# A change to a kernel

A Trainium2 kernel in Tile for eight cores. Each change is traced through the code before it is run; then its result is given, and at the end why.

## The inputs

From the reference program:

~~~python
kernel_name = 'mk_flamingo_gated_d1_seqx_r4_0554d2'
~~~

The reference program's inputs, by name, type and shape, before any split over the cores:

~~~text
x: bfloat16 [8, 256, 256]
ctx_768: bfloat16 [8, 120, 192]
g_xattn: bfloat16 [1]
g_ffn: bfloat16 [1]
L0_xattn_Wq: bfloat16 [256, 512]
L0_xattn_Wk: bfloat16 [192, 512]
L0_xattn_Wv: bfloat16 [192, 512]
L0_xattn_Wout: bfloat16 [512, 256]
L0_xattn_bout: bfloat16 [256]
L0_ffn_gate_w: bfloat16 [256, 8]
L0_ffn_w_gate: bfloat16 [8, 256, 512]
L0_ffn_w_up: bfloat16 [8, 256, 512]
L0_ffn_w_down: bfloat16 [8, 512, 256]
L0_ffn_ws_gate: bfloat16 [256, 512]
L0_ffn_ws_up: bfloat16 [256, 512]
L0_ffn_ws_down: bfloat16 [512, 256]
~~~

## The kernel

This version passes the check below.

~~~python
import concourse.bass as bass
from concourse import mybir
from concourse.libnrt import PhysicalAddress, get_dma_mask_from_physical, logical_to_physical_core_id
from concourse.masks import make_identity
F32 = mybir.dt.float32
BF16 = mybir.dt.bfloat16
ACT = mybir.ActivationFunctionType
ALU = mybir.AluOpType
AX = mybir.AxisListType
HEADS = 8
NCTX = 120
LN_EPS = 1e-5
TOPK_EPS = 1e-20
CAP = 128
def input_shard_spec():
    cores = ("core_a", "core_b", "hbm")
    return {"x": (cores, None, None), "ctx_768": (cores, None, None)}
def kernel(tc, ins, outs):
    nc = tc.nc
    out = outs[0]
    x = ins["x"]
    ctx = ins["ctx_768"]
    from contextlib import ExitStack
    with ExitStack() as es:
        cp = es.enter_context(tc.sbuf_pool(name="const", bufs=1))
        wp = es.enter_context(tc.sbuf_pool(name="work", bufs=1))
        hp = es.enter_context(tc.sbuf_pool(name="hid", bufs=6))
        pp = es.enter_context(tc.psum_pool(name="ps", bufs=6))
        rp = es.enter_context(tc.sbuf_pool(name="rest", bufs=1))
        yp = es.enter_context(tc.psum_pool(name="yps", bufs=1))
        def bank(dt=F32):
            n = 512 if dt == F32 else 1024
            return pp.tile([128, n], dt, name="bank", tag="bank")
        xs = cp.tile([128, 2, 256], BF16, name="xs")
        nc.sync.dma_start(out=xs[:], in_=x[0].rearrange("(p t) h -> p t h", t=2))
        cs = cp.tile([NCTX, 192], BF16, name="cs")
        nc.scalar.dma_start(out=cs[:], in_=ctx[0])
        wk = cp.tile([96, 2, 512], BF16, name="wk")
        nc.sync.dma_start(out=wk[:], in_=ins["L0_xattn_Wk"].rearrange("(p c) n -> p c n", c=2))
        wq = cp.tile([128, 2, 512], BF16, name="wq")
        nc.scalar.dma_start(out=wq[:], in_=ins["L0_xattn_Wq"].rearrange("(p c) n -> p c n", c=2))
        nc.scalar.preload_act_table_set("natural_log_exp_and_others")
        wo = cp.tile([128, 4, 256], BF16, name="wo")
        nc.sync.dma_start(out=wo[:], in_=ins["L0_xattn_Wout"].rearrange("(k p) n -> p k n", p=128))
        gx = cp.tile([128, 2], BF16, name="gx")
        nc.sync.dma_start(out=gx[:, 0:1], in_=ins["g_xattn"][:].partition_broadcast(128))
        nc.sync.dma_start(out=gx[:, 1:2], in_=ins["g_ffn"][:].partition_broadcast(128))
        wv = cp.tile([96, 2, 512], BF16, name="wv")
        nc.sync.dma_start(out=wv[:], in_=ins["L0_xattn_Wv"].rearrange("(p c) n -> p c n", c=2))
        gw = cp.tile([128, 2, 8], BF16, name="gw")
        nc.sync.dma_start(out=gw[:], in_=ins["L0_ffn_gate_w"].rearrange("(p c) e -> p c e", c=2))
        WG, WU, WD = [None] * 9, [None] * 9, [None] * 9
        def shared_in(dst, src, c, n, name):
            dst[0] = cp.tile([128, c, n], BF16, name=name)
            return dst[0], ins[src].rearrange("(p c) n -> p c n", c=c)
        def experts_in(dst, src, c, n, lo, hi):
            tile = cp.tile([128, hi - lo, c, n], BF16, name=f"{src}{lo}")
            for e in range(lo, hi):
                dst[e + 1] = tile[:, e - lo]
            nc.sync.dma_start(out=tile[:], in_=ins[src][lo:hi].rearrange("e (p c) n -> p e c n", c=c))
        for dst, src in ((WG, "L0_ffn_ws_gate"), (WU, "L0_ffn_ws_up")):
            t_, i_ = shared_in(dst, src, 2, 512, src)
            nc.sync.dma_start(out=t_[:], in_=i_)
        bo = cp.tile([1, 256], BF16, name="bo")
        nc.sync.dma_start(out=bo[:], in_=ins["L0_xattn_bout"][:].unsqueeze(0))
        boT = cp.tile([128, 2], BF16, name="boT")
        nc.sync.dma_start(out=boT[:], in_=ins["L0_xattn_bout"].rearrange("(p c) -> p c", c=2))
        experts_in(WG, "L0_ffn_w_gate", 2, 512, 0, 4)
        experts_in(WU, "L0_ffn_w_up", 2, 512, 0, 4)
        experts_in(WD, "L0_ffn_w_down", 4, 256, 0, 4)
        for lo in (4, 6):
            experts_in(WG, "L0_ffn_w_gate", 2, 512, lo, lo + 2)
            experts_in(WU, "L0_ffn_w_up", 2, 512, lo, lo + 2)
        td, di = shared_in(WD, "L0_ffn_ws_down", 4, 256, "wd0")
        nc.sync.dma_start(out=td[:, 0:2], in_=di[:, 0:2])
        experts_in(WD, "L0_ffn_w_down", 4, 256, 4, 6)
        experts_in(WD, "L0_ffn_w_down", 4, 256, 6, 8)
        nc.sync.dma_start(out=td[:, 2:4], in_=di[:, 2:4])
        order = es.enter_context(ExitStack())
        order.enter_context(
            tc.manual_schedule(
                engines={mybir.EngineType.PE, mybir.EngineType.Activation, mybir.EngineType.DVE, mybir.EngineType.Pool}
            )
        )
        ident = cp.tile([128, 128], BF16, name="ident")
        make_identity(nc, ident[:])
        ones = cp.tile([128, 128], BF16, name="ones")
        nc.vector.memset(ones[:], 1.0)
        eps = cp.tile([128, 1], F32, name="eps")
        nc.vector.memset(eps[:], LN_EPS)
        kbd = cp.tile([128, 4, 2, NCTX], BF16, name="kbd")
        nc.vector.memset(kbd[:], 0.0)
        vx = cp.tile([NCTX, 8, 65], BF16, name="vx")
        nc.vector.memset(vx[:, :, 64:65], 1.0)
        upper = cp.tile([128, 128], BF16, name="upper")
        nc.gpsimd.memset(upper[:], 1.0)
        nc.gpsimd.affine_select(
            out=upper[:], in_=upper[:], compare_op=ALU.is_gt, fill=0.0, base=0, pattern=[[1, 128]], channel_multiplier=-1
        )
        ioti = cp.tile([128, 256], mybir.dt.int32, name="ioti")
        nc.gpsimd.iota(ioti[:], pattern=[[1, 256]], base=1, channel_multiplier=0)
        iot = cp.tile([128, 256], BF16, name="iot")
        nc.gpsimd.tensor_copy(iot[:], ioti[:])
        every = cp.tile([128, 7, 2, 256], BF16, name="every")
        nc.gpsimd.memset(every[:], 0.0)
        ioth = cp.tile([128, 512], mybir.dt.float16, name="ioth")
        nc.gpsimd.iota(ioth[:], pattern=[[1, 512]], base=1, channel_multiplier=0, allow_small_or_imprecise_dtypes=True)
        yoP = cp.tile([128, 2, 640], BF16, name="yoP")
        nc.gpsimd.memset(yoP[:], 0.0)
        ones8 = cp.tile([128, 8], F32, name="ones8")
        nc.gpsimd.memset(ones8[:], 1.0)
        offx = wp.tile([128, 9], F32, name="offx")
        nc.gpsimd.memset(offx[:], 0.0)
        spare = yp.tile([128, 512], F32, name="spare", tag="yb0")
        def warm(n):
            for _ in range(n):
                nc.tensor.matmul(spare[:, 0:128], ones[:], ones[:], start=True, stop=True, skip_group_check=True)
        warm(19)
        st1 = wp.tile([128, 2, 6], F32, name="st1")
        mv1 = wp.tile([128, 2, 2], F32, name="mv1")
        rs1 = wp.tile([128, 2], F32, name="rs1")
        xn = wp.tile([128, 2, 256], BF16, name="xn")
        for t in range(2):
            nc.vector.bn_stats(out=st1[:, t, :], in_=xs[:, t, :])
            nc.vector.bn_aggr(out=mv1[:, t, :], in_=st1[:, t, :])
            nc.scalar.activation(rs1[:, t : t + 1], mv1[:, t, 1:2], ACT.Ln, bias=eps[:])
            nc.scalar.activation(rs1[:, t : t + 1], rs1[:, t : t + 1], ACT.Exp, scale=-0.5)
        pxr = bank(BF16)[:, 0:512].rearrange("p (c n) -> p c n", c=2)
        for t in range(2):
            for c in range(2):
                nc.tensor.transpose(pxr[:, c, t * 128 : (t + 1) * 128], xs[:, t, c::2], ident[:])
        pc = bank(BF16)
        pcv = pc[:96, 0:240].rearrange("p (c n) -> p c n", c=2)
        for c in range(2):
            nc.tensor.transpose(pcv[:, c, :], cs[:, c::2], ident[:NCTX, :NCTX])
        cT = cp.tile([96, 2, NCTX], BF16, name="cT")
        nc.vector.tensor_copy(cT[:], pcv)
        def normalize(t):
            nc.vector.tensor_scalar(
                xn[:, t, :], xs[:, t, :], mv1[:, t, 0:1], rs1[:, t : t + 1], ALU.subtract, ALU.mult
            )
        normalize(0)
        xsT = wp.tile([128, 2, 256], BF16, name="xsT")
        nc.vector.tensor_copy(xsT[:, 0, :], pxr[:, 0, :])
        nc.scalar.copy(xsT[:, 1, :], pxr[:, 1, :])
        normalize(1)
        tgc = wp.tile([128, 2], F32, name="tgc")
        tg2 = cp.tile([128, 2], F32, name="tg2")
        tgb = cp.tile([128, 256], BF16, name="tgb")
        nc.gpsimd.memset(tgb[:], 0.0)
        tgbT = wp.tile([128, 2], BF16, name="tgbT")
        warm(3)
        pks = [bank(), bank()]
        def keys(m):
            pkv = pks[m // 2][:, 0:240].rearrange("p (m n) -> p m n", m=2)
            for c in range(2):
                nc.tensor.matmul(pkv[:, m % 2, :], wk[:, c, m * 128 : (m + 1) * 128], cT[:, c, :], start=(c == 0), stop=(c == 1))
        def kcopy_half(m2, a, eng):
            pkv = pks[m2][:, 0:240].rearrange("p (m n) -> p m n", m=2)
            eng(kbd[64 * a : 64 * a + 64, 2 * m2 : 2 * m2 + 2, a, :], pkv[64 * a : 64 * a + 64])
        xT = wp.tile([128, 2, 256], BF16, name="xT")
        def x_t(t):
            ps = bank(BF16)
            for c in range(2):
                nc.tensor.transpose(ps[:, c * 128 : (c + 1) * 128], xn[:, t, c::2], ident[:])
            nc.vector.tensor_copy(xT[:, :, t * 128 : (t + 1) * 128], ps[:, 0:256].rearrange("p (c n) -> p c n", c=2))
        keys(0)
        keys(1)
        kcopy_half(0, 0, nc.scalar.copy)
        kcopy_half(0, 1, nc.scalar.copy)
        x_t(0)
        keys(2)
        keys(3)
        nc.vector.tensor_scalar(tgc[:], gx[:], 30.0, -30.0, ALU.min, ALU.max)
        nc.scalar.activation(tgc[:], tgc[:], ACT.Exp, scale=2.0)
        x_t(1)
        kcopy_half(1, 0, nc.scalar.copy)
        kcopy_half(1, 1, nc.vector.tensor_copy)
        nc.vector.tensor_scalar(tgc[:], tgc[:], 1.0, None, ALU.add)
        nc.vector.reciprocal(tgc[:], tgc[:])
        nc.vector.tensor_scalar(tg2[:], tgc[:], -2.0, 1.0, ALU.mult, ALU.add)
        qT = wp.tile([128, 4, 256], BF16, name="qT")
        def queries(t):
            ps = bank()
            for k in range(4):
                for c in range(2):
                    nc.tensor.matmul(
                        ps[:, k * 128 : (k + 1) * 128], wq[:, c, k * 128 : (k + 1) * 128], xT[:, c, t * 128 : (t + 1) * 128],
                        start=(c == 0), stop=(c == 1),
                    )
            return ps
        def query_copy(t, ps):
            for g in range(2):
                nc.scalar.mul(
                    qT[:, 2 * g : 2 * g + 2, t * 128 : (t + 1) * 128],
                    ps[:, g * 256 : (g + 1) * 256].rearrange("p (m n) -> p m n", m=2), 0.125,
                )
        woT = wp.tile([128, 2, 512], BF16, name="woT")
        wot = yp.tile([128, 1024], BF16, name="wot", tag="yb1")[:].rearrange("p (c n) -> p c n", c=2)
        def wout_t(c):
            for k in range(4):
                nc.tensor.transpose(wot[:, c, k * 128 : (k + 1) * 128], wo[:, k, c::2], ident[:])
            nc.scalar.copy(woT[:, c, :], wot[:, c, :])
        pq0 = queries(0)
        query_copy(0, pq0)
        pq1 = queries(1)
        negm = wp.tile([128, 2, 8], BF16, name="negm")
        eT = wp.tile([NCTX, 2, 8, 128], BF16, name="eT")
        att = wp.tile([128, 2, 512], BF16, name="att")
        rsum = wp.tile([128, 2, 8], F32, name="rsum")
        aT = wp.tile([128, 2, 4, 128], BF16, name="aT")
        pst, pav, pat = {}, {}, {}
        def maxes(t, g):
            psim = bank()
            for pr in range(2):
                k = g * 2 + pr
                nc.tensor.matmul(
                    psim[:, pr * 240 : (pr + 1) * 240], qT[:, k, t * 128 : (t + 1) * 128],
                    kbd[:, k].rearrange("p a n -> p (a n)"), start=True, stop=True,
                )
            nc.vector.tensor_reduce(
                out=negm[:, t, g * 4 : g * 4 + 4], in_=psim[:, 0:480].rearrange("p (h n) -> p h n", h=4),
                axis=AX.X, op=ALU.max, negate=True,
            )
        def sims(t, g):
            pst[t, g] = bank()
            for j in range(4):
                k, a = g * 2 + j // 2, j % 2
                nc.tensor.matmul(
                    pst[t, g][:NCTX, j * 128 : (j + 1) * 128], kbd[:, k, a, :], qT[:, k, t * 128 : (t + 1) * 128],
                    start=(j == 0), stop=False, skip_group_check=True,
                )
        def exps(t, g):
            for j in range(4):
                h = g * 4 + j
                nc.tensor.matmul(
                    pst[t, g][:NCTX, j * 128 : (j + 1) * 128], negm[:, t, h : h + 1].to_broadcast([128, NCTX]), ident[:],
                    start=False, stop=(j == 3), skip_group_check=True,
                )
            nc.scalar.activation(
                eT[:, t, g * 4 : g * 4 + 4, :], pst[t, g][:NCTX, :].rearrange("p (h n) -> p h n", h=4), ACT.Exp
            )
        def av(t, g):
            pav[t, g] = bank()
            for j in range(4):
                h = g * 4 + j
                nc.tensor.matmul(pav[t, g][:, j * 65 : (j + 1) * 65], eT[:, t, h, :], vx[:, h, :], start=True, stop=True)
        def norm(t, g):
            v = pav[t, g][:, 0:260].rearrange("p (h d) -> p h d", h=4)
            r = rsum[:, t, g * 4 : g * 4 + 4]
            nc.vector.reciprocal(r, v[:, :, 64])
            nc.vector.tensor_tensor(
                att[:, t, g * 256 : (g + 1) * 256].rearrange("p (h d) -> p h d", h=4),
                v[:, :, 0:64], r.unsqueeze(2).to_broadcast([128, 4, 64]), ALU.mult,
            )
        def att_t(t, g):
            pat[t, g] = bank(BF16)
            for k in range(2):
                kk = 2 * g + k
                nc.tensor.transpose(pat[t, g][:, k * 128 : (k + 1) * 128], att[:, t, kk * 128 : (kk + 1) * 128], ident[:])
        def att_copy(t, g, eng):
            eng(aT[:, t, 2 * g : 2 * g + 2, :], pat[t, g][:, 0:256].rearrange("p (k n) -> p k n", k=2))
        def wout(t, g):
            for k in range(2 * g, 2 * g + 2):
                nc.tensor.matmul(
                    po[t][:, 0:256], aT[:, t, k, :], wo[:, k, :], start=False, stop=(k == 3), skip_group_check=True
                )
        gws = wp.tile([128, 2, 8], F32, name="gws")
        gwc = wp.tile([128, 2, 2, 8], BF16, name="gwc")
        wps = wp.tile([128, 4, 8], F32, name="wps")
        wpr = wp.tile([128, 4, 2, 8], BF16, name="wpr")
        def high_low(dst, src, eng):
            eng.tensor_copy(dst[:, :, 0, :], src)
            eng.tensor_tensor(dst[:, :, 1, :], src, dst[:, :, 0, :], ALU.subtract)
        def flat(v):
            return v.rearrange("p a e -> p (a e)")
        def centre():
            ps = bank()
            for c in range(2):
                nc.tensor.matmul(ps[:, 0:8], ones[:], gw[:, c, :], start=(c == 0), stop=(c == 1))
            nc.vector.scalar_tensor_tensor(
                gws[:], ps[:, 0:8].unsqueeze(1).to_broadcast([128, 2, 8]), -1.0 / 256.0, gw[:], ALU.mult, ALU.add
            )
            high_low(gwc, gws[:], nc.gpsimd)
        lg = {}
        def wprime():
            ps = bank()[:, 0:64].rearrange("p (k n) -> p k n", k=4)
            for k in range(4):
                for c in range(2):
                    nc.tensor.matmul(
                        ps[:, k, :], woT[:, c, k * 128 : (k + 1) * 128], flat(gwc[:, c]), start=(c == 0), stop=(c == 1)
                    )
            nc.vector.tensor_reduce(
                out=wps[:], in_=ps.rearrange("p k (a e) -> p k e a", a=2), axis=AX.X, op=ALU.add
            )
            high_low(wpr, wps[:], nc.vector)
        def logits_x():
            lg["ps"] = bank()[:, 0:32].rearrange("p (t n) -> p t n", t=2)
            for c in range(2):
                nc.tensor.matmul(
                    lg["ps"], tgbT[:, c : c + 1].to_broadcast([128, 128]),
                    flat(gwc[:, c]).unsqueeze(1).to_broadcast([128, 2, 16]), start=(c == 0), stop=False, skip_group_check=True,
                )
            for t in range(2):
                for c in range(2):
                    nc.tensor.matmul(
                        lg["ps"][:, t, :], xsT[:, c, t * 128 : (t + 1) * 128], flat(gwc[:, c]),
                        start=False, stop=False, skip_group_check=True,
                    )
        def logits_a(t, g):
            for k in range(2 * g, 2 * g + 2):
                nc.tensor.matmul(
                    lg["ps"][:, t, :], aT[:, t, k, :], flat(wpr[:, k]), start=False, stop=(k == 3), skip_group_check=True
                )
        def residual(dst, t, start):
            nc.tensor.matmul(dst, ident[:], xs[:, t, :], start=start, stop=False, skip_group_check=True)
            nc.tensor.matmul(dst, ones[:], tgb[:], start=False, stop=False, skip_group_check=True)
        maxes(0, 0)
        query_copy(1, pq1)
        maxes(0, 1)
        wout_t(0)
        pv = bank()
        for c in range(2):
            nc.tensor.matmul(pv[:NCTX, :], cT[:, c, :], wv[:, c, :], start=(c == 0), stop=(c == 1))
        nc.scalar.activation(
            vx[:, :, 0:64], pv[:NCTX, :].rearrange("p (h d) -> p h d", h=8), ACT.Copy, scale=tg2[:NCTX, 0:1]
        )
        nc.gpsimd.tensor_scalar(tgb[0:1, :], bo[:], tg2[0:1, 0:1], None, ALU.mult)
        nc.gpsimd.tensor_scalar(tgbT[:], boT[:], tg2[:, 0:1], None, ALU.mult)
        maxes(1, 0)
        sims(0, 0)
        exps(0, 0)
        maxes(1, 1)
        sims(0, 1)
        exps(0, 1)
        sims(1, 0)
        exps(1, 0)
        sims(1, 1)
        av(0, 0)
        exps(1, 1)
        av(0, 1)
        norm(0, 0)
        wout_t(1)
        po = [yp.tile([128, 512], F32, name=f"po{t}", tag=f"yb{t}") for t in range(2)]
        centre()
        norm(0, 1)
        av(1, 0)
        att_t(0, 0)
        residual(po[0][:, 0:256], 0, True)
        att_copy(0, 0, nc.scalar.copy)
        norm(1, 0)
        att_t(0, 1)
        att_copy(0, 1, nc.scalar.copy)
        av(1, 1)
        norm(1, 1)
        wprime()
        wout(0, 0)
        att_t(1, 0)
        att_copy(1, 0, nc.scalar.copy)
        wout(0, 1)
        logits_x()
        residual(po[1][:, 0:256], 1, True)
        att_t(1, 1)
        att_copy(1, 1, nc.scalar.copy)
        logits_a(0, 0)
        logits_a(0, 1)
        wout(1, 0)
        logits_a(1, 0)
        logits_a(1, 1)
        wout(1, 1)
        x2 = wp.tile([128, 2, 256], BF16, name="x2")
        st2 = wp.tile([128, 2, 6], F32, name="st2")
        mv2 = wp.tile([128, 2, 2], F32, name="mv2")
        rs2 = wp.tile([128, 2], F32, name="rs2")
        hrs = wp.tile([128, 2], F32, name="hrs")
        nmr = wp.tile([128, 2], F32, name="nmr")
        x2T = wp.tile([128, 2, 256], BF16, name="x2T")
        def stats2(t):
            nc.vector.bn_stats(out=st2[:, t, :], in_=po[t][:, 0:256])
            nc.vector.bn_aggr(out=mv2[:, t, :], in_=st2[:, t, :])
        def rstd2(t):
            nc.scalar.activation(rs2[:, t : t + 1], mv2[:, t, 1:2], ACT.Ln, bias=eps[:])
            nc.scalar.activation(rs2[:, t : t + 1], rs2[:, t : t + 1], ACT.Exp, scale=-0.5)
        def transposed(src, t, dst, eng):
            ps = bank(BF16)
            for c in range(2):
                nc.tensor.transpose(ps[:, c * 128 : (c + 1) * 128], src[:, t, c::2], ident[:])
            eng(dst[:, :, t * 128 : (t + 1) * 128], ps[:, 0:256].rearrange("p (c n) -> p c n", c=2))
        y = bank()[:].rearrange("p (t n) -> p t n", t=2)
        def again(t, steps):
            terms = [(ident[:], xs[:, t, :]), (ones[:], tgb[:])] + [(aT[:, t, k, :], wo[:, k, :]) for k in range(4)]
            for i in steps:
                nc.tensor.matmul(
                    y[:, t, :], *terms[i], start=(t == 0 and i == 0), stop=False, skip_group_check=True
                )
        def negmean(t):
            nc.vector.scalar_tensor_tensor(nmr[:, t : t + 1], mv2[:, t, 0:1], -1.0, rs2[:, t : t + 1], ALU.mult, ALU.mult)
        def second_norm(t):
            nc.scalar.activation(
                x2[:, t, :], po[t][:, 0:256], ACT.Identity, bias=nmr[:, t : t + 1], scale=rs2[:, t : t + 1]
            )
        lgs = wp.tile([128, 2, 8], F32, name="lgs")
        mx = wp.tile([128, 2, 8], F32, name="mx")
        mr = wp.tile([128, 2, 8], F32, name="mr")
        mask = wp.tile([128, 2, 8], BF16, name="mask")
        again(0, range(6))
        stats2(0)
        rstd2(0)
        nc.vector.tensor_reduce(out=lgs[:], in_=lg["ps"].rearrange("p t (a e) -> p t e a", a=2), axis=AX.X, op=ALU.add)
        negmean(0)
        second_norm(0)
        for t in range(2):
            nc.vector.max(out=mx[:, t, :], in_=lgs[:, t, :])
        stats2(1)
        rstd2(1)
        nc.vector.memset(mx[:, :, 2:8], 3.0e38)
        for t in range(2):
            nc.vector.match_replace(out=mr[:, t, :], in_to_replace=mx[:, t, :], in_values=lgs[:, t, :], imm_value=-3.0e38)
        nc.vector.tensor_tensor(mask[:], mr[:], lgs[:], ALU.not_equal)
        negmean(1)
        second_norm(1)
        dl = wp.tile([128, 2, 8], F32, name="dl")
        ppos = bank()
        pposv = ppos[:, 0:16].rearrange("p (t e) -> p t e", t=2)
        for t in range(2):
            nc.tensor.matmul(ppos[:, 32:40], ones[:], mask[:, t, :], start=(t == 0), stop=(t == 1))
        nc.tensor.matmul(pposv[:, 0, :], upper[:], mask[:, 0, :], start=True, stop=True)
        nc.tensor.matmul(pposv[:, 1, :], ones[:], mask[:, 0, :], start=True, stop=False)
        nc.tensor.matmul(pposv[:, 1, :], upper[:], mask[:, 1, :], start=False, stop=True)
        again(1, range(2))
        slot = wp.tile([128, 2, 8], F32, name="slot")
        nc.vector.scalar_tensor_tensor(slot[:], pposv, 1.0, mask[:], ALU.add, ALU.mult)
        cnt = wp.tile([1, 8], mybir.dt.int32, name="cnt")
        nc.vector.tensor_scalar(cnt[:], ppos[0:1, 32:40], float(CAP), 1.0, ALU.min, ALU.max)
        tot = wp.tile([1, 9], mybir.dt.int32, name="tot")
        G = cp.tile([128, 8, 2, CAP], BF16, name="G")
        def onehot(e, eng=nc.vector):
            for t in range(2):
                eng.tensor_scalar(G[:, e, t, :], iot[:, 0:CAP], slot[:, t, e : e + 1], None, ALU.is_equal)
        onehot(0)
        transposed(x2, 0, x2T, nc.vector.tensor_copy)
        transposed(x2, 1, x2T, nc.vector.tensor_copy)
        nc.vector.tensor_tensor(dl[:], lgs[:], mx[:, :, 0:1].to_broadcast([128, 2, 8]), ALU.subtract)
        nc.vector.scalar_tensor_tensor(
            dl[:], dl[:], 0.5, rs2[:].unsqueeze(2).to_broadcast([128, 2, 8]), ALU.mult, ALU.mult
        )
        nc.vector.tensor_copy(tot[:, 0:8], ppos[0:1, 32:40])
        nc.vector.tensor_tensor_scan(offx[:, 1:9], ones8[:], ppos[:, 32:40], 0.0, ALU.mult, ALU.add)
        oint = wp.tile([1, 8], mybir.dt.int32, name="oint")
        nc.vector.tensor_copy(oint[:], offx[0:1, 0:8])
        nc.vector.tensor_reduce(out=tot[:, 8:9], in_=ppos[0:1, 32:40], axis=AX.X, op=ALU.max)
        xgp = bank()
        gbank, ubank = [bank(), bank()], [bank(), bank()]
        sp = yp.tile([128, 512], F32, name="sp", tag="yb0")
        yop = yp.tile([128, 512], F32, name="yop", tag="yb1")
        sgs, hids = {}, {}
        def activate(key, b):
            sgs[key] = hp.tile([128, 512], BF16, name="sg", tag="sg")
            nc.scalar.activation(sgs[key][:], gbank[b][:], ACT.Silu)
        def product(key, b):
            hids[key] = hp.tile([128, 512], BF16, name="hd", tag="hd")
            nc.vector.tensor_tensor(hids[key][:], ubank[b][:], sgs[key][:], ALU.mult)
        def shared_product(key, b, half):
            if half == 0:
                hids[key] = wp.tile([128, 512], BF16, name=f"hd_{key}")
            o = slice(half * 256, (half + 1) * 256)
            nc.vector.scalar_tensor_tensor(
                hids[key][:, o], ubank[b][:, o], tg2[:, 1:2], sgs[key][:, o], ALU.mult, ALU.mult
            )
        def shared_mm(half, ps, w):
            for j in range(2):
                for c in range(2):
                    nc.tensor.matmul(
                        ps[:, j * 256 : (j + 1) * 256], w[:, c, half * 2 + j :: 4], x2T[:, c, :], start=(c == 0), stop=(c == 1)
                    )
        xgs = {}
        def load_widths():
            _, ns = nc.values_load_multi_w_load_instructions(
                cnt[0:1, 0:8], engines=[mybir.EngineType.PE], min_val=1, max_val=CAP,
                skip_runtime_bounds_check_because="cnt is clamped to 1 .. CAP when it is written",
            )
            regs = [nc.tensor.shape_register(e) for e in range(8)]
            for e in range(0, 8, 4):
                nc.tensor.move_shape(regs[e : e + 4], [[(1, n)] for n in ns[e : e + 4]])
            return regs
        def gather(e, dynamic=True):
            for c in range(2):
                for t in range(2):
                    o, r = xgp[:, c * CAP : (c + 1) * CAP], G[:, e, t, :]
                    if dynamic:
                        o, r = o.shape_from_register(widths[e]), r.shape_from_register(widths[e])
                    nc.tensor.matmul(o, x2[:, t, c::2], r, start=(t == 0), stop=(t == 1), skip_group_check=True)
            xgs[e] = hp.tile([128, 2, CAP], BF16, name="xg", tag="xg")
            nc.scalar.copy(xgs[e][:], xgp[:, 0 : 2 * CAP].rearrange("p (c n) -> p c n", c=2))
        junk = wp.tile([128, 1], F32, name="junk")
        nc.scalar.activation(junk[:], x2[:, 1, 0:1], ACT.Silu)
        th = wp.tile([128, 2, 8], F32, name="th")
        nc.scalar.activation(th[:], dl[:], ACT.Tanh)
        gather(0, dynamic=False)
        onehot(1)
        onehot(2)
        for e in range(3, 7):
            onehot(e, nc.gpsimd)
        pd = wp.tile([128, 2, 8], F32, name="pd")
        pe_ = wp.tile([128, 2, 8], F32, name="pe")
        nc.vector.tensor_scalar(pd[:], th[:], -1.0, 1.0, ALU.mult, ALU.add)
        nc.vector.reciprocal(pd[:], pd[:])
        nc.vector.scalar_tensor_tensor(pe_[:], th[:], 1.0, pd[:], ALU.add, ALU.mult)
        shared_mm(0, gbank[0], WG[0])
        activate("s0", 0)
        shared_mm(0, ubank[0], WU[0])
        widths = load_widths()
        gather(1)
        shared_mm(1, gbank[1], WG[0])
        activate("s1", 1)
        shared_mm(1, ubank[1], WU[0])
        for half in range(2):
            shared_product("s0", 0, half)
        pm = wp.tile([128, 2, 8], F32, name="pm")
        ss = wp.tile([128, 2, 2], F32, name="ss")
        den = wp.tile([128, 2], F32, name="den")
        rd = wp.tile([128, 2], F32, name="rd")
        wt = wp.tile([128, 2, 8], F32, name="wt")
        nc.vector.tensor_tensor(pm[:], pe_[:], mask[:], ALU.mult)
        nc.vector.tensor_reduce(out=ss[:, 0, :], in_=pe_[:], axis=AX.X, op=ALU.add)
        for half in range(2):
            shared_product("s1", 1, half)
        nc.vector.tensor_reduce(out=ss[:, 1, :], in_=pm[:], axis=AX.X, op=ALU.add)
        nc.vector.scalar_tensor_tensor(den[:], ss[:, 0, :], TOPK_EPS, ss[:, 1, :], ALU.mult, ALU.add)
        def finish_weights():
            nc.vector.reciprocal(rd[:], den[:])
            nc.vector.scalar_tensor_tensor(
                wt[:], pm[:], tg2[:, 1:2], rd[:].unsqueeze(2).to_broadcast([128, 2, 8]), ALU.mult, ALU.mult
            )
        mk = wp.tile([128, 2, 8], F32, name="mk")
        psl = wp.tile([128, 2, 8], F32, name="psl")
        smx = wp.tile([128, 2, 8], F32, name="smx")
        wab = wp.tile([128, 2, 2], F32, name="wab")
        scr = wp.tile([128, 8], F32, name="scr")
        sg2 = wp.tile([128, 2, 2, 512], BF16, name="sg2")
        sgw = wp.tile([128, 2, 512], BF16, name="sgw")
        ssb = wp.tile([128, 4, 256], BF16, name="ssb")
        def packed_slots():
            nc.vector.scalar_tensor_tensor(mk[:], slot[:], float(CAP), mask[:], ALU.is_le, ALU.mult)
            nc.vector.tensor_tensor(psl[:], slot[:], offx[:, 0:8].unsqueeze(1).to_broadcast([128, 2, 8]), ALU.add)
            nc.vector.tensor_tensor(psl[:], psl[:], mk[:], ALU.mult)
            for t in range(2):
                nc.vector.max(out=smx[:, t, :], in_=psl[:, t, :])
            for t in range(2):
                for j in range(2):
                    nc.vector.scalar_tensor_tensor(
                        scr[:], psl[:, t, :], smx[:, t, j : j + 1], wt[:, t, :], ALU.is_equal, ALU.mult,
                        accum_out=wab[:, t, j : j + 1],
                    )
        def scatter_rows(t):
            for j in range(2):
                nc.vector.tensor_scalar(
                    sg2[:, t, j, :], ioth[:], smx[:, t, j : j + 1], wab[:, t, j : j + 1], ALU.is_equal, ALU.mult
                )
            nc.gpsimd.tensor_tensor(sgw[:, t, :], sg2[:, t, 0, :], sg2[:, t, 1, :], ALU.add)
        def scatter_weights():
            v = xgp[:].bitcast(BF16).rearrange("p (q n) -> p q n", q=4)
            for q in range(4):
                for t in range(2):
                    nc.tensor.transpose(v[:, q, t * 128 : (t + 1) * 128], sgw[:, t, q * 128 : (q + 1) * 128], ident[:])
            nc.vector.tensor_copy(ssb[:], v)
        def shared_down(half):
            hd = hids[f"s{half}"]
            for j in range(2):
                m = half * 2 + j
                for t in range(2):
                    nc.tensor.matmul(
                        y[:, t, :], hd[:, j * 256 + t * 128 : j * 256 + (t + 1) * 128], WD[0][:, m, :],
                        start=False, stop=False, skip_group_check=True,
                    )
        def gate_up(e):
            b = e % 2
            for ps, w in ((gbank[b], WG[e + 1]), (ubank[b], WU[e + 1])):
                for m in range(4):
                    for c in range(2):
                        nc.tensor.matmul(
                            ps[:, m * CAP : (m + 1) * CAP].shape_from_register(widths[e]), w[:, c, m::4],
                            xgs[e][:, c, :].shape_from_register(widths[e]),
                            start=(c == 0), stop=(c == 1), skip_group_check=True,
                        )
            activate(e, b)
        def down(e):
            o = yot[e % 2][:, 0 : 2 * CAP].rearrange("p (c n) -> p c n", c=2)
            for c in range(2):
                for m in range(4):
                    d, r = o[:, c, :], hids[e][:, m * CAP : (m + 1) * CAP]
                    if e >= 2:
                        d, r = d.shape_from_register(widths[e]), r.shape_from_register(widths[e])
                    nc.tensor.matmul(
                        d, WD[e + 1][:, m, c * 128 : (c + 1) * 128], r, start=(m == 0), stop=(m == 3), skip_group_check=True
                    )
            if e == 0:
                _, offs[:] = nc.values_load_multi_w_load_instructions(
                    oint[0:1, 0:8], engines=[mybir.EngineType.Activation], min_val=0, max_val=512,
                    skip_runtime_bounds_check_because="sums of counts, 512 in all",
                )
            nc.scalar.copy(yoP[:, :, bass.ds(offs[e], CAP)], o)
        offs = []
        yot = [sp, yop]
        yos = wp.tile([128, 4, 256], BF16, name="yos")
        def turn(q):
            ps = [gbank[0], ubank[0], gbank[1], ubank[1]][q][:].bitcast(BF16)
            for c in range(2):
                nc.tensor.transpose(ps[:, c * 128 : (c + 1) * 128], yoP[:, c, q * 128 : (q + 1) * 128], ident[:])
            (nc.scalar.copy if q % 2 == 0 else nc.vector.tensor_copy)(yos[:, q, :], ps[:, 0:256])
        def scatter(q):
            for t in range(2):
                nc.tensor.matmul(
                    y[:, t, :], ssb[:, q, t * 128 : (t + 1) * 128], yos[:, q, :], start=False, stop=(q == 3), skip_group_check=True
                )
        trio = [mybir.EngineType.PE, mybir.EngineType.Activation, mybir.EngineType.DVE]
        bounded = "counts of 256 tokens"
        for i in range(8):
            gate_up(i)
            if i + 2 < 8:
                gather(i + 2)
            if i == 0:
                again(1, range(2, 6))
            if i == 6:
                most = nc.values_load(
                    tot[0:1, 8:9], engines=trio, min_val=0, max_val=256, skip_runtime_bounds_check_because=bounded
                )
            product(i, i % 2)
            if i == 0:
                finish_weights()
                packed_slots()
            if i in (2, 3):
                scatter_rows(i - 2)
            if i == 1:
                onehot(7)
            if i >= 2:
                down(i - 2)
            if i == 6:
                scatter_weights()
                shared_down(0)
        down(6)
        down(7)
        shared_down(1)
        for q in range(4):
            turn(q)
        for q in range(4):
            scatter(q)
        def rest(e):
            g2 = rp.tile([128, 2, 128], BF16, name="g2", tag="g2")
            for t in range(2):
                nc.vector.tensor_scalar(g2[:, t, :], iot[:, CAP : CAP + 128], slot[:, t, e : e + 1], None, ALU.is_equal)
            for c in range(2):
                for t in range(2):
                    nc.tensor.matmul(xgp[:, c * 128 : (c + 1) * 128], x2[:, t, c::2], g2[:, t, :], start=(t == 0), stop=(t == 1))
            xg = rp.tile([128, 2, 128], BF16, name="xg2", tag="xg2")
            nc.scalar.copy(xg[:], xgp[:, 0:256].rearrange("p (c n) -> p c n", c=2))
            for ps, w in ((gbank[0], WG[e + 1]), (ubank[0], WU[e + 1])):
                for m in range(4):
                    for c in range(2):
                        nc.tensor.matmul(
                            ps[:, m * 128 : (m + 1) * 128], w[:, c, m::4], xg[:, c, :], start=(c == 0), stop=(c == 1)
                        )
            sg = rp.tile([128, 512], BF16, name="sg", tag="rsg")
            nc.scalar.activation(sg[:], gbank[0][:], ACT.Silu)
            hd = rp.tile([128, 512], BF16, name="hd", tag="rhd")
            nc.vector.tensor_tensor(hd[:], ubank[0][:], sg[:], ALU.mult)
            for t in range(2):
                nc.vector.tensor_scalar(g2[:, t, :], g2[:, t, :], wt[:, t, e : e + 1], None, ALU.mult)
                nc.tensor.matmul(sp[:, t * 128 : (t + 1) * 128], g2[:, t, :], ident[:], start=True, stop=True)
            sb = rp.tile([128, 2, 128], BF16, name="ssb", tag="rssb")
            nc.vector.tensor_copy(sb[:], sp[:, 0:256].rearrange("p (t n) -> p t n", t=2))
            for m in range(4):
                nc.tensor.matmul(
                    yop[:, 0:256], hd[:, m * 128 : (m + 1) * 128], WD[e + 1][:, m, :], start=(m == 0), stop=(m == 3)
                )
            yo = rp.tile([128, 256], BF16, name="yo", tag="ryo")
            nc.scalar.copy(yo[:], yop[:, 0:256])
            for t in range(2):
                nc.tensor.matmul(y[:, t, :], sb[:, t, :], yo[:], start=False, stop=True, skip_group_check=True)
        with tc.If(most > CAP, preferred_fallthrough_block=False):
            for e in range(8):
                n = nc.values_load(
                    tot[0:1, e : e + 1], engines=trio, min_val=0, max_val=256, skip_runtime_bounds_check_because=bounded
                )
                with tc.If(n > CAP):
                    rest(e)
        order.close()
        ob = wp.tile([128, 2, 256], BF16, name="ob")
        with tc.collective(replica_groups=[list(range(8))], shared_outs=[every[:]], sems=2) as cc:
            for t in range(2):
                nc.scalar.copy(ob[:, t, :], y[:, t, :])
            for arm in tc.SwitchCoreId([mybir.EngineType.Pool], n=128):
                rank = arm.logical % 8
                base = arm.logical - rank
                root = logical_to_physical_core_id(base, arm.node_id_4)
                if rank:
                    dst = PhysicalAddress.from_phys(root, node_id=arm.node_id_4)
                    for t in range(2):
                        cc.remote_dma(
                            every[:, rank - 1, t, :], ob[:, t, :], remote_sem=cc.sems[t],
                            pid=dst.pnc, routing_id=dst.rid,
                            dma_engine_mask=get_dma_mask_from_physical(arm.pa.phys, root),
                        )
                else:
                    inc = 0
                    for r in range(1, 8):
                        src = logical_to_physical_core_id(base + r, arm.node_id_4)
                        inc += bin(get_dma_mask_from_physical(src, root)).count("1")
                    cc.wait_entry_barrier(synchronizes=[every[:]])
                    for t in range(2):
                        cc.wait_inc(cc.sems[t], inc, acquire=[every[:, :, t, :]])
        ov = out.rearrange("r (p t) h -> p r t h", t=2)
        for t in range(2):
            nc.sync.dma_start(out=ov[:, 0, t, :], in_=ob[:, t, :])
            nc.scalar.dma_start(out=ov[:, 1:8, t, :], in_=every[:, :, t, :])
~~~

## The check

Each version is built for the chip and then run in the instruction-level simulator with its race detector on. The run must end, and the outputs must be finite and agree with the reference within bounds. A version can fail by a data race, a semaphore race, a deadlock, NaN or inf, wrong values, a read of memory that it has not written, or a refusal by the build. The simulator fills memory that was never written with NaN and refuses most reads of bytes that still belong to an earlier tile. Tile gives a tile its slot at its first write; tiles of one tag take their slots in the order in which the code first writes them, while other ready work may be reordered; a deadlock over slots is found when the kernel is built.

## Change 1, to the kernel above

~~~diff
--- before.py
+++ after.py
@@ -327,6 +327,8 @@
         )
         nc.gpsimd.tensor_scalar(tgb[0:1, :], bo[:], tg2[0:1, 0:1], None, ALU.mult)
         nc.gpsimd.tensor_scalar(tgbT[:], boT[:], tg2[:, 0:1], None, ALU.mult)
+        wus = cp.tile([128, 2, 512], BF16, name="wus")
+        nc.gpsimd.tensor_scalar(wus[:], WU[0][:], tg2[:, 1:2], 1.0, ALU.mult, ALU.mult)
         maxes(1, 0)
         sims(0, 0)
         exps(0, 0)
@@ -417,33 +419,40 @@
         for t in range(2):
             nc.vector.match_replace(out=mr[:, t, :], in_to_replace=mx[:, t, :], in_values=lgs[:, t, :], imm_value=-3.0e38)
         nc.vector.tensor_tensor(mask[:], mr[:], lgs[:], ALU.not_equal)
-        negmean(1)
-        second_norm(1)
+        nc.vector.tensor_scalar(x2[:, 1, :], po[1][:, 0:256], mv2[:, 1, 0:1], rs2[:, 1:2], ALU.subtract, ALU.mult)
+        junk = wp.tile([128, 1], F32, name="junk")
+        nc.scalar.activation(junk[:], rs2[:, 1:2], ACT.Silu)
         dl = wp.tile([128, 2, 8], F32, name="dl")
         ppos = bank()
         pposv = ppos[:, 0:16].rearrange("p (t e) -> p t e", t=2)
-        for t in range(2):
-            nc.tensor.matmul(ppos[:, 32:40], ones[:], mask[:, t, :], start=(t == 0), stop=(t == 1))
         nc.tensor.matmul(pposv[:, 0, :], upper[:], mask[:, 0, :], start=True, stop=True)
         nc.tensor.matmul(pposv[:, 1, :], ones[:], mask[:, 0, :], start=True, stop=False)
         nc.tensor.matmul(pposv[:, 1, :], upper[:], mask[:, 1, :], start=False, stop=True)
+        for t in range(2):
+            nc.tensor.matmul(ppos[:, 32:40], ones[:], mask[:, t, :], start=(t == 0), stop=(t == 1))
         again(1, range(2))
         slot = wp.tile([128, 2, 8], F32, name="slot")
         nc.vector.scalar_tensor_tensor(slot[:], pposv, 1.0, mask[:], ALU.add, ALU.mult)
         cnt = wp.tile([1, 8], mybir.dt.int32, name="cnt")
-        nc.vector.tensor_scalar(cnt[:], ppos[0:1, 32:40], float(CAP), 1.0, ALU.min, ALU.max)
         tot = wp.tile([1, 9], mybir.dt.int32, name="tot")
         G = cp.tile([128, 8, 2, CAP], BF16, name="G")
-        def onehot(e, eng=nc.vector):
-            for t in range(2):
-                eng.tensor_scalar(G[:, e, t, :], iot[:, 0:CAP], slot[:, t, e : e + 1], None, ALU.is_equal)
+        def onehot(e):
+            for t in range(2):
+                nc.vector.tensor_scalar(G[:, e, t, :], iot[:, 0:CAP], slot[:, t, e : e + 1], None, ALU.is_equal)
+        def onehot_pool(e):
+            for t in range(2):
+                nc.gpsimd.tensor_scalar(G[:, e, t, :], iot[:, 0:CAP], slot[:, t, e : e + 1], None, ALU.is_equal)
         onehot(0)
+        nc.vector.tensor_scalar(cnt[:], ppos[0:1, 32:40], float(CAP), 1.0, ALU.min, ALU.max)
         transposed(x2, 0, x2T, nc.vector.tensor_copy)
-        transposed(x2, 1, x2T, nc.vector.tensor_copy)
         nc.vector.tensor_tensor(dl[:], lgs[:], mx[:, :, 0:1].to_broadcast([128, 2, 8]), ALU.subtract)
         nc.vector.scalar_tensor_tensor(
             dl[:], dl[:], 0.5, rs2[:].unsqueeze(2).to_broadcast([128, 2, 8]), ALU.mult, ALU.mult
         )
+        transposed(x2, 1, x2T, nc.scalar.copy)
+        for e in range(2, 8):
+            onehot_pool(e)
+        onehot(1)
         nc.vector.tensor_copy(tot[:, 0:8], ppos[0:1, 32:40])
         nc.vector.tensor_tensor_scan(offx[:, 1:9], ones8[:], ppos[:, 32:40], 0.0, ALU.mult, ALU.add)
         oint = wp.tile([1, 8], mybir.dt.int32, name="oint")
@@ -460,13 +469,6 @@
         def product(key, b):
             hids[key] = hp.tile([128, 512], BF16, name="hd", tag="hd")
             nc.vector.tensor_tensor(hids[key][:], ubank[b][:], sgs[key][:], ALU.mult)
-        def shared_product(key, b, half):
-            if half == 0:
-                hids[key] = wp.tile([128, 512], BF16, name=f"hd_{key}")
-            o = slice(half * 256, (half + 1) * 256)
-            nc.vector.scalar_tensor_tensor(
-                hids[key][:, o], ubank[b][:, o], tg2[:, 1:2], sgs[key][:, o], ALU.mult, ALU.mult
-            )
         def shared_mm(half, ps, w):
             for j in range(2):
                 for c in range(2):
@@ -492,42 +494,22 @@
                     nc.tensor.matmul(o, x2[:, t, c::2], r, start=(t == 0), stop=(t == 1), skip_group_check=True)
             xgs[e] = hp.tile([128, 2, CAP], BF16, name="xg", tag="xg")
             nc.scalar.copy(xgs[e][:], xgp[:, 0 : 2 * CAP].rearrange("p (c n) -> p c n", c=2))
-        junk = wp.tile([128, 1], F32, name="junk")
-        nc.scalar.activation(junk[:], x2[:, 1, 0:1], ACT.Silu)
         th = wp.tile([128, 2, 8], F32, name="th")
-        nc.scalar.activation(th[:], dl[:], ACT.Tanh)
-        gather(0, dynamic=False)
-        onehot(1)
-        onehot(2)
-        for e in range(3, 7):
-            onehot(e, nc.gpsimd)
         pd = wp.tile([128, 2, 8], F32, name="pd")
         pe_ = wp.tile([128, 2, 8], F32, name="pe")
-        nc.vector.tensor_scalar(pd[:], th[:], -1.0, 1.0, ALU.mult, ALU.add)
-        nc.vector.reciprocal(pd[:], pd[:])
-        nc.vector.scalar_tensor_tensor(pe_[:], th[:], 1.0, pd[:], ALU.add, ALU.mult)
-        shared_mm(0, gbank[0], WG[0])
-        activate("s0", 0)
-        shared_mm(0, ubank[0], WU[0])
-        widths = load_widths()
-        gather(1)
-        shared_mm(1, gbank[1], WG[0])
-        activate("s1", 1)
-        shared_mm(1, ubank[1], WU[0])
-        for half in range(2):
-            shared_product("s0", 0, half)
         pm = wp.tile([128, 2, 8], F32, name="pm")
         ss = wp.tile([128, 2, 2], F32, name="ss")
         den = wp.tile([128, 2], F32, name="den")
         rd = wp.tile([128, 2], F32, name="rd")
         wt = wp.tile([128, 2, 8], F32, name="wt")
-        nc.vector.tensor_tensor(pm[:], pe_[:], mask[:], ALU.mult)
-        nc.vector.tensor_reduce(out=ss[:, 0, :], in_=pe_[:], axis=AX.X, op=ALU.add)
-        for half in range(2):
-            shared_product("s1", 1, half)
-        nc.vector.tensor_reduce(out=ss[:, 1, :], in_=pm[:], axis=AX.X, op=ALU.add)
-        nc.vector.scalar_tensor_tensor(den[:], ss[:, 0, :], TOPK_EPS, ss[:, 1, :], ALU.mult, ALU.add)
-        def finish_weights():
+        def weights():
+            nc.vector.tensor_scalar(pd[:], th[:], -1.0, 1.0, ALU.mult, ALU.add)
+            nc.vector.reciprocal(pd[:], pd[:])
+            nc.vector.scalar_tensor_tensor(pe_[:], th[:], 1.0, pd[:], ALU.add, ALU.mult)
+            nc.vector.tensor_tensor(pm[:], pe_[:], mask[:], ALU.mult)
+            nc.vector.tensor_reduce(out=ss[:, 0, :], in_=pe_[:], axis=AX.X, op=ALU.add)
+            nc.vector.tensor_reduce(out=ss[:, 1, :], in_=pm[:], axis=AX.X, op=ALU.add)
+            nc.vector.scalar_tensor_tensor(den[:], ss[:, 0, :], TOPK_EPS, ss[:, 1, :], ALU.mult, ALU.add)
             nc.vector.reciprocal(rd[:], den[:])
             nc.vector.scalar_tensor_tensor(
                 wt[:], pm[:], tg2[:, 1:2], rd[:].unsqueeze(2).to_broadcast([128, 2, 8]), ALU.mult, ALU.mult
@@ -573,8 +555,10 @@
                         y[:, t, :], hd[:, j * 256 + t * 128 : j * 256 + (t + 1) * 128], WD[0][:, m, :],
                         start=False, stop=False, skip_group_check=True,
                     )
+        def bank_of(e):
+            return e % 2
         def gate_up(e):
-            b = e % 2
+            b = bank_of(e)
             for ps, w in ((gbank[b], WG[e + 1]), (ubank[b], WU[e + 1])):
                 for m in range(4):
                     for c in range(2):
@@ -615,32 +599,47 @@
                 )
         trio = [mybir.EngineType.PE, mybir.EngineType.Activation, mybir.EngineType.DVE]
         bounded = "counts of 256 tokens"
-        for i in range(8):
+        gather(0, dynamic=False)
+        nc.scalar.activation(th[:], dl[:], ACT.Tanh)
+        shared_mm(0, gbank[0], WG[0])
+        activate("s0", 0)
+        shared_mm(0, ubank[0], wus)
+        widths = load_widths()
+        gather(1)
+        shared_mm(1, gbank[1], WG[0])
+        activate("s1", 1)
+        shared_mm(1, ubank[1], wus)
+        product("s0", 0)
+        weights()
+        gate_up(0)
+        product("s1", 1)
+        packed_slots()
+        product(0, 0)
+        for i in range(1, 8):
+            if i + 1 < 8:
+                gather(i + 1)
             gate_up(i)
-            if i + 2 < 8:
-                gather(i + 2)
-            if i == 0:
-                again(1, range(2, 6))
+            if i == 7:
+                product(6, 0)
+            if i in (1, 2):
+                again(1, range(2 * i, 2 * i + 2))
             if i == 6:
                 most = nc.values_load(
                     tot[0:1, 8:9], engines=trio, min_val=0, max_val=256, skip_runtime_bounds_check_because=bounded
                 )
-            product(i, i % 2)
-            if i == 0:
-                finish_weights()
-                packed_slots()
-            if i in (2, 3):
-                scatter_rows(i - 2)
-            if i == 1:
-                onehot(7)
+            if i < 6:
+                product(i, i % 2)
+            if i in (1, 2):
+                scatter_rows(i - 1)
             if i >= 2:
                 down(i - 2)
             if i == 6:
                 scatter_weights()
-                shared_down(0)
         down(6)
+        product(7, 1)
+        shared_down(0)
+        shared_down(1)
         down(7)
-        shared_down(1)
         for q in range(4):
             turn(q)
         for q in range(4):
~~~

### Trace

**Step 1. Hunks in order.**
- H1: new SBUF tile `wus` [128,2,512] BF16 in `cp`, written on Pool from `WU[0]` and `tg2[:, 1:2]`.
- H2: `x2[:, 1, :]` moves from ACT to DVE. `junk` moves up and reads `rs2`. The `ppos[:, 32:40]` matmuls go last in that bank. `cnt` is written later. `onehot_pool` makes e = 2..7, the second `x2T` copy goes to ACT, and `onehot(1)` is on DVE.
- H3: `shared_product` is removed, along with tiles `hd_s0` and `hd_s1`.
- H4: `junk`, Tanh, the gathers, shared matmuls and weight chain leave this place. `weights()` is defined.
- H5: `bank_of(e)` returns `e % 2`.
- H6: the main section is reordered. `product("s0"/"s1")` uses tag "hd" (6 slots), products 6 and 7 are delayed, `again(1, ...)` is split, and both `shared_down` calls go to the end.

**Step 2. `wus`.** The operands are SBUF tiles, an fp32 [P,1] scalar and an immediate, on Pool; no PSUM is touched. `tg2` was written by DVE earlier in the code (`nc.vector.tensor_scalar(tg2[:], tgc[:], -2.0, 1.0, ...)`), and `WU[0]` by the `L0_ffn_ws_up` DMA. Does the algebra hold? Before, hid = (x2·WU)·tg2·silu; now it is (x2·(WU·tg2))·silu with `shared_mm(.., wus)`. The column tg2 is one value on all partitions, since `gx` is `partition_broadcast`, so scaling per contraction partition is scaling by a constant. One extra BF16 rounding of the weights remains, a relative error of at most 2^-8 per element. Space: 2 KiB per partition is added, and two 1 KiB tiles go.

Pool may stall on that DMA ahead of `high_low(gwc, ...)`. The DMA is on the sync queue and waits on nothing from Pool, so this is delay only.

**Step 3. `x2[:, 1, :]`.** `(po[1] - mean) * rs2` equals the former `rs2*po - mean*rs2`. `mv2` and `rs2` for t = 1 are written by `stats2(1)` and `rstd2(1)` before it. There is one PSUM tensor input and two fp32 pointer scalars, so the one-PSUM-input rule is met. `nmr[:, 1]` has no reader left. `junk` reads `rs2[:, 1:2]` after its Exp; it is at most about 316, so finite.

**Step 4. `ppos` bank.** New order: `pposv[:,0]` start+stop; `pposv[:,1]` start, then accumulate; `[32:40]` start, then accumulate. The Trainium skill's PSUM page says a start clears the written bits of the whole bank but not the data. Is a group open when another starts? Each pair is finished before the next start, so earlier sums remain as data. `slot` reads the bank after all five matmuls in code order, and Tile tracks dependencies by bank, so DVE does not meet PE there.

**Step 5. One-hots and counts.** `onehot(0)` precedes `gather(0)`, `onehot(1)` precedes `gather(1)`, and Pool writes `G[:, 2..7]` before `gather(2)` at i = 1. All eight are covered; the removed `onehot(7)` at i = 1 is replaced. Pool reads `iot` and `slot`, both SBUF. `cnt` is still written before `load_widths()`, and `widths` is assigned before `gather(1)`.

**Step 6. Names.** `finish_weights`, `shared_product` and `onehot(e, nc.gpsimd)` have no remaining callers. `weights()` runs after Tanh writes `th`, and `dl` is written before that. `packed_slots` follows `weights()`, so `wt` exists. `scatter_rows(0)` and `(1)` at i = 1, 2 follow `packed_slots`.

**Step 7. Unwritten columns.** `gather(0, dynamic=False)` fills `xgp` columns 0..255 before any dynamic gather. `shared_mm(0)` fills all 512 columns of `gbank[0]` and `ubank[0]` before `gate_up(0)`, and `shared_mm(1)` those of bank pair 1 before `gate_up(1)`. `down(0)` and `down(1)` are full width before the dynamic ones. Full-width `activate` and `product` calls therefore read finite data.

**Step 8. Gate/up banks by hand.**
- `product("s0", 0)` precedes `gate_up(0)`, which overwrites pair 0. `product("s1", 1)` comes after `gate_up(0)` but before `gate_up(1)`. `product(0, 0)` precedes `gate_up(2)`.
- Middle: at i = 4, `gate_up(4)` overwrites pair 0 after `product(2, 0)`.
- Last: `gate_up(6)` uses pair 0 after `product(4, 0)`. `gate_up(7)` uses pair 1 after `product(5, 1)`. `product(6, 0)` is issued after `gate_up(7)`, which does not touch pair 0. `product(7, 1)` precedes `turn`.

No pair is overwritten before its product. `down(6)` follows `product(6)`, and `down(7)` follows `product(7)`.

**Step 9. Tag "hd", the suspicion.** First writes run s0, s1, 0, 1, 2, 3, 4, ... with 6 slots, and s0 and s1 are read only by `shared_down` after `down(6)`. Does `product(4)`, the seventh, wait for s0? If slots went in strict rotation, it would wait for `shared_down(0)`, which PE reaches only after `down(4)` needs `hids[4]`: a cycle. Tile, however, takes slots from a free pool. In the printed base, `y` holds a "bank" slot to the end; counting y, ppos, two transposes, xgp, gbank0, ubank0, strict rotation over 6 would put ubank0 on y's slot and deadlock. So rotation is excluded by that count.

Live tiles then: at `product(4)`, tile 0 was released by `down(0)` at i = 2 and tile 1 by `down(1)` at i = 3. Live are s0, s1, 2, 3, plus the new one: five of six. At `product(6)`, live are s0, s1, 5, 6; at `product(7)`, s0, s1, possibly 6, and 7. This never exceeds six.

**Step 10. Bank tag and engine cycles.** The last six live are y, xgp and the four gate/up banks, so ppos must be released. Its readers (`slot`, `cnt`, `tot`, the scan, the max) are all on DVE before `product("s0")` and need nothing from the shared matmuls. ACT order is junk, x2T copy, xg copy 0, Tanh, Silu s0, xg copy 1, Silu s1, Silu 0; PE supplies the copies and the Silus in the same order, and junk and Tanh read `rs2` and `dl`, written before them, so no wait turns back.

**Step 11. `y`, `xgp`, `yoP`.** `again(1, range(2))`, then `range(2,4)` at i = 1 and `range(4,6)` at i = 2, gives all six terms once. Both `shared_down` calls add to y before `scatter`. `gather(7)` at i = 6 precedes `scatter_weights`, which reuses xgp after its ACT copy. `down` keeps order 0..7, so `yoP` tails are overwritten in the needed order. `offs` is loaded at e = 0, and `oint` is written earlier.

**Step 12. Weighing.** No ordering, coverage or arithmetic fault was found. The riskiest new access is `hids["s0"]`, kept in tag "hd" through eight later products. It is closed by `down(i - 2)` releasing expert tiles into a free pool, with at most five or so of `bufs=6` live. A small remaining risk is the BF16 rounding in `wus`. The forecast is a pass.

Verdict before the run: it passes the check (chance of passing: 86 in 100).

### Result

The version passed the check.

## Why change 1 passed

A near version read memory that it had not written, or went out of bounds:

~~~text
concourse.bass_interp.WorkerFailure: Worker process crashed during simulation: 1 (exit code 1), 2 (exit code 1), 3 (exit code 1), 4 (exit code 1), 5 (exit code 1), 6 (exit code 1), 7 (exit code 1), 8 (exit code 1)
Worker 1 raised RuntimeError: Attempt to read data for psum tensor bank_559 (id: 39) accessed memory that's potentially conflicting with
- bank_288 (line 33, id: 10)
- bank_343 (line 33, id: 16)
- bank_534 (line 33, 
~~~

From that version to this one:

~~~diff
--- before.py
+++ after.py
@@ -557,5 +557,5 @@
                     )
         def bank_of(e):
-            return 1 if e == 0 else e % 2
+            return e % 2
         def gate_up(e):
             b = bank_of(e)
@@ -607,13 +607,13 @@
         widths = load_widths()
         gather(1)
-        gate_up(0)
+        shared_mm(1, gbank[1], WG[0])
+        activate("s1", 1)
+        shared_mm(1, ubank[1], wus)
         product("s0", 0)
         weights()
-        shared_mm(1, gbank[0], WG[0])
-        activate("s1", 0)
-        shared_mm(1, ubank[0], wus)
-        product(0, 1)
+        gate_up(0)
+        product("s1", 1)
         packed_slots()
-        product("s1", 0)
+        product(0, 0)
         for i in range(1, 8):
             if i + 1 < 8:
~~~

The place where it could most easily have broken is the first use of bank pair 1. `gate_up` writes only through `ps[:, m * CAP : (m + 1) * CAP].shape_from_register(widths[e])`, so columns beyond an expert's count stay as they were, while `activate` reads `gbank[b][:]` and `product` reads `ubank[b][:]`, all 512 columns.

Here `return e % 2` puts expert 0 on pair 0, which `shared_mm(0, gbank[0], WG[0])` and `shared_mm(0, ubank[0], wus)` have filled. Before `gate_up(1)` pair 1 is filled by `shared_mm(1, gbank[1], WG[0])` and `shared_mm(1, ubank[1], wus)`: two halves of 256 columns each.

In the near version `return 1 if e == 0 else e % 2` sent `gate_up(0)` to pair 1, while both shared halves went to pair 0. Nothing had filled pair 1. The refused read was of `bank_559`, likely `gbank[1]` in the Silu of expert 0: its unwritten columns still belonged to earlier "bank" tiles such as `bank_288` and `bank_343`. The deciding rule, that most reads of bytes still held by an earlier tile are refused, this one among them, comes from the check's own text and the message.

On a chip. No chip run of this version is shown, and a pass in the simulator leaves that open.

The trace in hindsight. The forecast was right. Step 7 decided it: it names the full-width `shared_mm` fill of each pair before that pair's first dynamic `gate_up`, which is exactly what the near version lacked. Step 12 ranked `hids["s0"]` in tag "hd" as the riskiest access instead; recounted in code order, five of six slots are live at each of `product(2)` to `product(5)` and fewer at the others, so that closing holds. Its "eight later products" is a miscount: `product("s1", 1)` and the eight expert products make nine before `shared_down(0)`, which changes nothing in the verdict. 

Step 9's free-pool conclusion was inferred from the bank count, not read from a printed allocator; the clean build settles that no slot cycle exists. The pass also settles the doubt about the extra rounding in `wus` for these inputs.

To carry over. When matmuls of register-held width share a PSUM tile with full-width readers, check, after any reordering or change of bank index, that a full-width write reaches each tile before its first narrow one.
